# A change to a kernel

A Trainium2 kernel in raw Bass. Each change is traced through the code before it is run; then its result is given, and at the end why.

## The inputs

The reference program's inputs, by name, type and shape:

~~~text
x: float32 [2, 2048, 512]
ctx_768: float32 [2, 128, 384]
g_xattn: float32 [2]
g_ffn: float32 [2]
L0_xattn_Wq: float32 [512, 512]
L0_xattn_bq: float32 [512]
L0_xattn_Wkv: float32 [1024, 384]
L0_xattn_bkv: float32 [1024]
L0_xattn_Wo: float32 [512, 512]
L0_xattn_bo: float32 [512]
L0_ffn_w_router: float32 [512]
L0_ffn_W_qkv: float32 [1536, 512]
L0_ffn_W_out: float32 [512, 512]
L0_ffn_g1: float32 [512]
L0_ffn_g2: float32 [512]
L0_ffn_W1: float32 [1365, 512]
L0_ffn_W2: float32 [1365, 512]
L0_ffn_W3: float32 [512, 1365]
L1_xattn_Wq: float32 [512, 1024]
L1_xattn_Wk: float32 [384, 1024]
L1_xattn_Wv: float32 [384, 1024]
L1_xattn_Wo: float32 [1024, 512]
L1_xattn_bo: float32 [512]
L1_ffn_w1: float32 [2048, 512]
L1_ffn_conv_w: float32 [2048, 1, 3]
L1_ffn_conv_b: float32 [2048]
L1_ffn_w2: float32 [512, 2048]
~~~

## The kernel

This version passes the check below. Parts that the changes do not touch are left out, as marked.

~~~python
from contextlib import ExitStack, contextmanager
import numpy as np
import concourse.bass as bass
from concourse import mybir
ALU = mybir.AluOpType
ACT = mybir.ActivationFunctionType
AX = mybir.AxisListType
F32 = mybir.dt.float32
F32R = mybir.dt.float32r
BF16 = mybir.dt.bfloat16
I8 = mybir.dt.int8
I32 = mybir.dt.int32
P = 128
NB = 2
S = 2048
D = 512
KD = D // P
CTX = 128
DC = 384
KC = DC // P
H = 16
TILE = 512
# ... lines 23 to 25 left out
HG = 4
GROUPS = H // HG
CAP = 256
HALVES = CAP // P
SEL = NB * CAP
# ... lines 31 to 33 left out
MC = DH2 // P
# ... lines 35 to 42 left out
    def sem(name):
        handles.append(nc.alloc_semaphore(name=prefix + name))
        return handles[-1]
# ... lines 46 to 48 left out
def need(eng, sem, value):
    if not (isinstance(value, int) and value <= 0):
        eng.wait_ge(sem, value)
# ... lines 52 to 71 left out
def constants(nc, ctx, io):
    c = {}
    def sb(name, shape, dt):
        c[name] = ctx.enter_context(nc.sbuf_tensor(name, shape, dt))
        return c[name]
    ident, identb = sb("ident", [P, P], F32), sb("identb", [P, P], BF16)
    ones = sb("ones", [P, P], F32)
    pick = sb("pick", [P, HG, P], BF16)
    half = sb("minus_half", [P, SUB], F32)
    graw, gates = sb("gates_raw", [P, 4], F32), sb("gates", [P, 4], F32)
    made, loaded = ctx.enter_context(nc.semaphore("const_made")), ctx.enter_context(nc.semaphore("gates_loaded"))
# ... lines 83 to 85 left out
        def _(sp):
            for n, name in enumerate(("g_xattn", "g_ffn")):
                sp.dma_start(graw[:, 2 * n:2 * n + 2],
                             io[name].rearrange("(a n) -> a n", a=1).to_broadcast([P, 2])).then_inc(loaded, 16)
# ... lines 90 to 106 left out
        def _(act):
            act.wait_ge(loaded, 32)
            act.activation(gates[:, :], graw[:, :], ACT.Tanh).then_inc(tanhs, 1)
    return c
def context_tensors(nc, ctx, L):
    sb = lambda n, s, d: ctx.enter_context(nc.sbuf_tensor(L["name"] + n, s, d))
    kh, kl = (sb(n, [P, L["inner"] // P, NB, CTX], F32R) for n in ("k_high", "k_low"))
    return kh, kl, sb("V", [P, NB, L["inner"]], F32)
class ContextStage:
    def __init__(self, nc, ctx, sem, io, L, kept_tensors, banks, side=None):
        sb = lambda n, s: ctx.enter_context(nc.sbuf_tensor(L["name"] + n, s, F32, side=side))
        inner, MT = L["inner"], L["inner"] // P
        self.io, self.L, self.banks = io, L, banks
        self.kh, self.kl, self.V = kept_tensors
        self.cT, self.wk, self.wv = sb("ctxT", [P, KC, NB * CTX]), sb("wk", [P, KC, inner]), sb("wv", [P, KC, inner])
        self.kT = sb("kT", [P, MT, NB, CTX])
        if L["bias"]:
            self.bk, self.bv = sb("bk", [P, MT]), sb("bv", [P, inner])
        self.loaded, self.made, self.kept_k, self.kept_v, self.high, self.low = (
            sem("kv_" + n) for n in ("loaded", "made", "kept_k", "kept_v", "high", "low"))
# ... lines 127 to 129 left out
        rows = lambda x: x.rearrange("(k p) n -> p k n", p=P)
        io, L = self.io, self.L
# ... lines 132 to 173 left out
    def keep_v(self, act, parts=None):
# ... lines 175 to 183 left out
NC = S // P
def chosen_tensors(nc, ctx):
    sb = lambda n, s, d=F32: ctx.enter_context(nc.sbuf_tensor("S_" + n, s, d, side="right"))
# ... lines 187 to 193 left out
def narrow_attention(nc, io, cst, L, chosen):
    dh, inner = L["dh"], L["inner"]
    QT = inner // P
    name = L["name"]
    scale = float(dh) ** -0.5
# ... lines 199 to 202 left out
    with stage_semaphores(nc, name) as sem, ExitStack() as ctx, ExitStack() as main:
        sb = lambda n, s, d=F32: main.enter_context(nc.sbuf_tensor(name + n, s, d))
# ... lines 205 to 219 left out
        kh, kl, V = context_tensors(nc, main, L)
        wqh, wql = sb("wq_high", [P, KD, inner], F32R), sb("wq_low", [P, KD, inner], F32R)
        bq, bo = sb("bq", [P, QT]), sb("bo", [P, D])
        X = sb("x", [P, SUB, D])
        xt = [sb(f"xT{i}", [P, KD, P]) for i in range(2)]
        xh, xl = sb("xT_high", [P, KD, TILE], F32R), sb("xT_low", [P, KD, TILE], F32R)
        qh, ql = sb("q_high", [P, QT, TILE], F32R), sb("q_low", [P, QT, TILE], F32R)
        oT = [sb("oT0", [P, QT, TILE]), oT_last]
        wq = oT_last[:, :, :].rearrange("p q n -> p (q n)").rearrange("p (k n) -> p k n", k=KD)
        pr = sb("probs", [P, HG, TILE])
        rz = sb("rz", [P, TILE])
        stats, mv = sb("stats", [P, SUB, BN]), sb("mv", [P, SUB, 2])
        var, rstd = sb("var", [P, SUB]), sb("rstd", [P, SUB])
        mx = sb("mx", [P, SUB, HG])
        m2 = sb("m2", [P, SUB, P], BF16)
        mT = sb("mT", [P, TILE], BF16)
# ... lines 236 to 244 left out
        OB = ctx.enter_context(nc.psum_tensor(name + "OB", [P, TILE], F32))
        ZB = ctx.enter_context(nc.psum_tensor(name + "ZB", [P, TILE], F32))
# ... lines 247 to 252 left out
        w_in, b_in, k_in = sem("w_in"), sem("b_in"), sem("rank_consts_in")
# ... lines 254 to 256 left out
        wo_ok, bo_ok, m2z = sem("wo_scaled"), sem("bo_scaled"), sem("m2_zeroed")
# ... lines 258 to 260 left out
        m_mm, m_mx, m_hi, m_lo, m_tr, m_te = (sem(n) for n in (
            "m_scores", "m_max", "m_hi", "m_lo", "m_transposed", "mT_ready"))
        s_mm, s_ex = sem("s_made"), sem("probs_ready")
        z_mm, pv, z_r, o_ok = sem("z_made"), sem("pv_made"), sem("rz_ready"), sem("oT_ready")
# ... lines 265 to 272 left out
        part, ranked, hots, found, id_kept, id_ok = (sem(n) for n in (
# ... lines 274 to 320 left out
        def normalise(act, s):
            q = chunk_at(s, ROUTE)
            if q is not None:
# ... lines 324 to 328 left out
                act.activation(N2[n % 2][:, c, :], R[n % 2][:, c, :], ACT.Identity, bias=shift[:, c:c + 1],
                               scale=rstd2[:, c:c + 1]).then_inc(p_xn, 1)
        def add_gated(act, s):
            q = chunk_at(s, ROUTE)
            if q is not None:
                (n, c), k = divmod(q, SUB), q + 1
                act.wait_ge(p_sh, 3 * k)
                act.wait_ge(p_xn, k)
                act.wait_ge(p_st, k)
                act.activation(R[n % 2][:, c, :], R[n % 2][:, c, :], ACT.Identity, bias=offset[:, c:c + 1],
                               scale=gain[:, c:c + 1]).then_inc(p_done, 1)
# ... lines 340 to 445 left out
        def choose(dve, s):
            for b in range(NB):
                cols, end = slice(b * NC, (b + 1) * NC), NC * (b + 1)
# ... lines 449 to 474 left out
        block = main.enter_context(nc.Block())
        @block.sync
        def _(sp):
            rows = lambda x: x.rearrange("(k p) n -> p k n", p=P)
# ... lines 479 to 503 left out
        def _(pool):
# ... lines 505 to 510 left out
            def low_x(n, c):
                pool.wait_ge(x_hi, SUB * n + c + 1)
                pool.tensor_tensor(xl[:, :, c * P:(c + 1) * P], xt[c % 2][:, :, :], xh[:, :, c * P:(c + 1) * P].bitcast(F32),
                                   ALU.subtract).then_inc(x_lo, 1)
# ... lines 515 to 543 left out
        def _(act):
            def keep_xT(n, c):
                act.wait_ge(x_tr, SUB * n + c + 1)
                need(act, x_lo, SUB * n + c - 1)
                act.activation(xt[c % 2][:, :, :], TX[:, :, :], ACT.Copy).then_inc(x_te, 1)
# ... lines 549 to 551 left out
                act.activation(xh[:, :, c * P:(c + 1) * P], xt[c % 2][:, :, :], ACT.Copy).then_inc(x_hi, 1)
            def keep_mT(k):
                act.wait_ge(m_tr, k + 1)
                act.activation(mT[:, :], mps, ACT.Copy).then_inc(m_te, 1)
            def keep_q(n, m, bank=PJ):
                act.wait_ge(q_mm, QT * n + m + 1)
                act.activation(qh[:, m, :], bank[:, :], ACT.Identity, bias=bq[:, m:m + 1]).then_inc(q_hi, 1)
            def guess_rz(k):
                need(act, o_ok, k - 1)
                act.wait_ge(z_mm, k)
                act.activation(rz[:, :], ZB[:, :], ACT.Ln).then_inc(z_ln, 1)
                act.wait_ge(z_ln, k)
                act.activation(rz[:, :], rz[:, :], ACT.Exp, scale=-1.0).then_inc(z_ex, 1)
# ... lines 565 to 567 left out
            act.wait_ge(w_in, 32)
            for k in range(KD):
                act.activation(wqh[:, k, :], wq[:, k, :], ACT.Copy).then_inc(wq_hi, 1)
# ... lines 571 to 577 left out
            for k in range(QT):
                act.activation(wo[:, k, :], wo[:, k, :], ACT.Copy, scale=tg).then_inc(wo_ok, 1)
            keep_mT(0)
            for s in range(SLOTS):
                n, j = divmod(s, GROUPS)
                last = n == STEPS - 1
                for g in range(HG):
                    act.wait_ge(s_mm, HG * s + g + 1)
                    act.activation(pr[:, g, :], SC[:, g, :], ACT.Exp, scale=scale).then_inc(s_ex, 1)
                if not last:
                    keep_q(n + 1, j)
                guess_rz(s + 1)
                normalise(act, s)
                turn_x = j == GROUPS - 1 and n + 2 < STEPS
                if turn_x:
                    keep_xT(n + 2, 0)
                    keep_xT(n + 2, 1)
                if s + 1 < SLOTS:
                    keep_mT(s + 1)
# ... lines 597 to 606 stand in the diff
            def transpose_x(n, c):
                pe.wait_ge(ln_x, SUB * n + c + 1)
                need(pe, x_te, SUB * n + c)
                if c == 0:
                    need(pe, fin, SUB * (n - 3) + SUB - 1)
                for k in range(KD):
                    mm = pe.transpose(TX[:, k, :], X[:, c, k * P:(k + 1) * P], ident[:, :])
                mm.then_inc(x_tr, 1)
            def project_q(n, m, bank=PJ, banks=1):
                pe.wait_ge(x_hi, SUB * (n + 1))
                pe.wait_ge(x_lo, SUB * (n + 1))
                need(pe, q_ev, QT * n + m + 1 - banks)
                for k in range(KD):
                    for w, x in ((wqh, xh), (wql, xh), (wqh, xl)):
                        mm = pe.matmul(bank[:, :], w[:, k, m * P:(m + 1) * P], x[:, k, :],
                                       start=k == 0 and x is xh and w is wqh, stop=k == KD - 1 and x is xl)
                mm.then_inc(q_mm, 1)
            def scores_for_max(s):
                n, j = divmod(s, GROUPS)
                pe.wait_ge(q_ev, s + 1)
                for c in range(SUB):
                    toks = slice(c * P, (c + 1) * P)
                    for g, f in heads_of():
                        mm = pe.matmul(SC[:, g, toks], qh[f, j, toks], kh[f, j, n // LAPS, :], start=True, stop=True)
                mm.then_inc(m_mm, 1)
            def turn_maxima(k):
                pe.wait_ge(m_lo, k + 1)
                for c in range(SUB):
                    mm = pe.transpose(mps[:, c * P:(c + 1) * P], m2[:, c, :], cst["identb"][:, :])
                mm.then_inc(m_tr, 1)
            def weigh(s):
                n, j = divmod(s, GROUPS)
                for g in range(HG):
                    v = (HG * j + g) * dh
                    mm = pe.matmul(OB[g * PV:(g + 1) * PV, :], V[:, n // LAPS, v:v + PV], pr[:, g, :],
                                   start=True, stop=True)
                mm.then_inc(pv, 1)
            def rank_free(s):
                need(pe, row_kept, s - ROW + 1)
                need(pe, sum_kept, sum(summed_at(i) is not None for i in range(s + 1)))
# ... lines 647 to 657 left out
            pe.wait_ge(stage.low, 1)
            scores_for_max(0)
            turn_maxima(0)
            for s in range(SLOTS):
# ... lines 662 to 664 left out
                pe.wait_ge(m_te, s + 1)
# ... lines 666 to 669 left out
                for g, f in heads_of():
                    pe.matmul(SC[:, g, :], cst["pick"][f, g, :], mT[f, :], start=False, stop=True).then_inc(s_mm, 1)
# ... lines 672 to 675 left out
                pe.wait_ge(s_ex, HG * (s + 1))
# ... lines 677 to 712 left out
        def _(dve):
# ... lines 714 to 743 left out
            def maxima(k):
                dve.wait_ge(m_mm, k + 1)
                dve.tensor_reduce(mx[:, :, :], SC[:, :, :].rearrange("p g (c x) -> p c g x", x=CTX),
                                  AX.X, ALU.max).then_inc(m_mx, 1)
                dve.wait_ge(m_mx, k + 1)
                need(dve, m_tr, k)
                m = by_slot(m2[:, :, :])
                dve.tensor_copy(m[:, :, :, 0], mx[:, :, :]).then_inc(m_hi, 1)
                dve.wait_ge(m_hi, k + 1)
                dve.tensor_tensor(m[:, :, :, 1], mx[:, :, :], m[:, :, :, 0], ALU.subtract).then_inc(m_lo, 1)
            def divide(s):
                dve.wait_ge(pv, s + 1)
                dve.tensor_tensor(oT[s // GROUPS % 2][:, s % GROUPS, :], OB[:, :], rz[:, :], ALU.mult).then_inc(o_ok, 1)
# ... lines 757 to 791 left out
                def _(sp):
                    stage.load(sp)
                    prefetch(sp)
                    for n in (STEPS - 2, STEPS - 1):
                        store(sp, n)
                    for par in range(2):
                        sp.wait_ge(stored[par], 32 * LAPS)
                @block.gpsimd
                def _(pool):
                    for c in range(SUB):
                        post_scales(pool, STEPS - 1, c)
                    gather(pool, 1)
                    pool.wait_ge(chosen["got"], 16 * 2 * NB * HALVES)
# ... lines 805 to 835 left out
                def _(dve):
                    for s in range(SLOTS, VIRTUAL):
                        add_out(dve, s)
                        score(dve, s)
                        compare(dve, s)
                        choose(dve, s)
                    stage.low_k(dve)
        spare_banks = [SC[:, HG - 1, :], TXF, PJ[:, :]]
        yield finish, spare_banks
def wide_attention(nc, io, cst, L, context=None):
    dh, inner = L["dh"], L["inner"]
    QT = inner // P
# ... lines 848 to 850 left out
    scale = float(dh) ** -0.5
    tg = cst["gates"][:, L["gate"]:L["gate"] + 1]
    with stage_semaphores(nc, name) as sem, ExitStack() as ctx:
        sb = lambda n, s, d=F32: ctx.enter_context(nc.sbuf_tensor(name + n, s, d))
        kh, kl, V = context or context_tensors(nc, ctx, L)
        RING, OT = 2 * QG, QT // QG
# ... lines 857 to 859 left out
        X = sb("x", [P, SUB, D])
# ... lines 861 to 863 left out
        qh, ql = sb("q_high", [P, RING, TILE], F32R), sb("q_low", [P, RING, TILE], F32R)
# ... lines 865 to 868 left out
        oT = sb("oT", [P, 2, 2, OT, TILE], F32R)
        oh, ol = [oT[:, i, 0, :, :] for i in range(2)], [oT[:, i, 1, :, :] for i in range(2)]
        of = sb("o", [P, TILE]) if QG == 1 else None
        pr = sb("probs", [P, HG, TILE])
        rz = sb("rz", [P, TILE])
        stats, mv = sb("stats", [P, SUB, BN]), sb("mv", [P, SUB, 2])
        var, rstd = sb("var", [P, SUB]), sb("rstd", [P, SUB])
        mx = sb("mx", [P, SUB, HG])
        m2 = sb("m2", [P, SUB, P], BF16)
        mT = sb("mT", [P, TILE], BF16)
# ... lines 879 to 899 left out
        OB = ctx.enter_context(nc.psum_tensor(name + "OB", [P, TILE], F32))
        ZB = ctx.enter_context(nc.psum_tensor(name + "ZB", [P, TILE], F32))
# ... lines 902 to 905 left out
        w_in, b_in = sem("w_in"), sem("b_in")
# ... lines 907 to 910 left out
        wo_sc, wo_hi, wo_lo, bo_ok, m2z = (sem(n) for n in ("wo_scaled", "wo_high", "wo_low", "bo_scaled", "m2_zeroed"))
# ... lines 912 to 914 left out
        m_mm, m_mx, m_hi, m_lo, m_tr, m_te = (sem(n) for n in (
            "m_scores", "m_max", "m_hi", "m_lo", "m_transposed", "mT_ready"))
        s_mm, s_ex = sem("s_made"), sem("probs_ready")
        z_mm, pv, z_r = sem("z_made"), sem("pv_made"), sem("rz_ready")
        o_ok, o_hi, o_lo = sem("o_divided"), sem("oT_high"), sem("oT_low")
# ... lines 920 to 943 left out
        block = ctx.enter_context(nc.Block())
# ... lines 945 to 1075 left out
            def keep_mT(k):
                act.wait_ge(m_tr, k + 1)
                act.activation(mT[:, :], mps, ACT.Copy).then_inc(m_te, 1)
# ... lines 1079 to 1156 left out
        def _(pe):
# ... lines 1158 to 1182 left out
            def scores_for_max(n, par, j):
                pe.wait_ge(q_ev, QT * n + QG * (j + 1))
                for t in range(QG):
                    i = QG * j + t
                    for c in range(SUB):
                        toks = slice(c * P, (c + 1) * P)
                        for g, f in heads_of(t):
                            mm = pe.matmul(SC[:, g, toks], qh[f, i % RING, toks], kh[f, i, par, :], start=True, stop=True)
                mm.then_inc(m_mm, 1)
            def turn_maxima(k):
                pe.wait_ge(m_lo, k + 1)
                for c in range(SUB):
                    mm = pe.transpose(mps[:, c * P:(c + 1) * P], m2[:, c, :], cst["identb"][:, :])
                mm.then_inc(m_tr, 1)
            def weigh(n, par, j, t):
                if t:
                    pe.wait_ge(o_lo, QT * n + QG * j + t)
                elif QG > 1:
                    need(pe, o_lo, QT * n + QG * j)
                for g in range(HG):
                    v = (HG * j + g) * dh + t * PV
                    mm = pe.matmul(OB[g * PV:(g + 1) * PV, :], V[:, par, v:v + PV], pr[:, g, :],
                                   start=True, stop=True)
                mm.then_inc(pv, 1)
# ... lines 1207 to 1218 left out
            def step(lap, par):
                n = 2 * lap + par
                first = isinstance(lap, int) and n == 0
                last = is_last(lap, par, 1)
                for j in range(GROUPS):
# ... lines 1224 to 1235 left out
                    units = [] if first and j < 2 or first and QG == 1 else out_units(lap, par, j)
# ... lines 1237 to 1306 left out
        def _(dve):
# ... lines 1308 to 1388 left out
            def maxima(k):
                dve.wait_ge(m_mm, k + 1)
                dve.tensor_reduce(mx[:, :, :], SC[:, :, :].rearrange("p g (c x) -> p c g x", x=CTX),
                                  AX.X, ALU.max).then_inc(m_mx, 1)
                dve.wait_ge(m_mx, k + 1)
                need(dve, m_tr, k)
                m = by_slot(m2[:, :, :])
                dve.tensor_copy(m[:, :, :, :, 0], by_head(mx[:, :, :])).then_inc(m_hi, 1)
                dve.wait_ge(m_hi, k + 1)
                dve.tensor_tensor(m[:, :, :, :, 1], by_head(mx[:, :, :]), m[:, :, :, :, 0], ALU.subtract).then_inc(m_lo, 1)
            def divide(n, par, j, t):
                dve.wait_ge(pv, QT * n + QG * j + t + 1)
                if QG == 1 and j == 0:
                    need(dve, w_mm, UNITS * (n - 1))
                if QG > 1 and t == 0 and j % 2 == 0:
                    need(dve, w_mm, UNITS * n - SUB if j == 0 else UNITS * n)
                if QG == 1:
                    need(dve, o_lo, QT * n + j)
                dve.tensor_tensor(of[:, :] if QG == 1 else OB[:, :], OB[:, :], rz[:, :], ALU.mult).then_inc(o_ok, 1)
# ... lines 1408 to 1420 left out
            def step(lap, par):
                n = 2 * lap + par
                first = isinstance(lap, int) and n == 0
# ... lines 1424 to 1468 left out
def layout(a):
    a = {k: np.asarray(v) for k, v in a.items()}
    c = np.ascontiguousarray
    kv = a["L0_xattn_Wkv"].reshape(H, 2, 32, DC)
# ... lines 1473 to 1487 left out
WP = 16
WH = WP // 2
WW = DH2 * D // P // WH
def weight_buffers(nc, ctx, sem, mean):
    sb = lambda n, s, d=F32: ctx.enter_context(nc.sbuf_tensor("W_" + n, s, d))
    return {"raw": [sb(f"raw{i}", [P, WW]) for i in range(2)], "whole": [sb(f"whole{i}", [P, WW], BF16) for i in range(2)],
            "tot": sb("tot", [P, WP]), "sums": sb("sums", [P, 2]), "inv": sb("inv", [P, 2]), "mean": mean,
            "magic": sb("magic", [P, 1]),
            "loaded": [sem(f"w_loaded{i}") for i in range(2)], "stored": [sem(f"w_stored{i}") for i in range(2)],
            **{n: sem("w_" + n) for n in ("summed", "spread", "folded", "means", "inverse", "rounded", "capped",
                                          "ready", "magic_ok")}}
def load_piece(sp, io, wb, i):
    w, j = wb["raw"][i % 2][:, :], i % WH
    if i < WH:
        parts = DH2 // WW
# ... lines 1503 to 1508 left out
def measure_piece(act, wb, i):
    act.wait_ge(wb["loaded"][i % 2], 16 * (i // 2 + 1))
    need(act, wb["summed"], i - 1)
    act.activation(wb["whole"][i % 2][:, :], wb["raw"][i % 2][:, :], ACT.Abs, accum_out=wb["tot"][:, i:i + 1])\
       .then_inc(wb["summed"], 1)
def weight_means(dve, wb, spread):
    dve.wait_ge(wb["spread"], 1)
    dve.tensor_reduce(wb["sums"][:, :], spread.rearrange("p (w q) -> p w q", w=2), AX.X, ALU.add)\
# ... lines 1517 to 1521 left out
    dve.reciprocal(wb["inv"][:, :], wb["mean"][:, :]).then_inc(wb["inverse"], 1)
def round_piece(act, wb, i):
    act.wait_ge(wb["loaded"][i % 2], 16 * (WH + i // 2 + 1))
    act.activation(wb["raw"][i % 2][:, :], wb["raw"][i % 2][:, :], ACT.Identity, bias=wb["magic"][:, :],
                   scale=wb["inv"][:, i // WH:i // WH + 1]).then_inc(wb["rounded"], 1)
def cap_piece(dve, wb, i):
    raw = wb["raw"][i % 2][:, :]
    dve.wait_ge(wb["rounded"], i + 1)
    dve.tensor_scalar(raw, raw, ROUND, 1.0, ALU.subtract, ALU.min).then_inc(wb["capped"], 1)
    dve.wait_ge(wb["capped"], i + 1)
    if i >= 2:
        dve.wait_ge(wb["stored"][i % 2], 16 * (i // 2))
    dve.tensor_scalar(wb["whole"][i % 2][:, :], raw, -1.0, None, ALU.max).then_inc(wb["ready"], 1)
def store_piece(sp, io, wb, i):
    sp.wait_ge(wb["ready"], i + 1)
    sp.dma_start(io["w1b_d" if i < WH else "w2b_d"][:, i % WH * WW:(i % WH + 1) * WW], wb["whole"][i % 2][:, :])\
      .then_inc(wb["stored"][i % 2], 16)
def choice_layer(nc, io, cst, context, mean, chosen, narrow, finish, banks):
    NS = NB * HALVES
    HD = D // H
    QT = D // P
    scale = float(HD) ** -0.5
    tgf = cst["gates"][:, 2:3]
# ... lines 1545 to 1551 stand in the diff
        def prefetch(sp):
            rows = lambda x: x.rearrange("(k p) n -> p k n", p=P)
            for n, g in enumerate(("g1", "g2")):
                sp.dma_start(gf[:, n, :], io[g].rearrange("(a n) -> a n", a=1).to_broadcast([P, D])).then_inc(w_in, 16)
            sp.dma_start(maskf[:, :, :], io["c_masks"]).then_inc(w_in, 16)
            sp.dma_start(wqkv[:, :, :], rows(io["WqkvT"])).then_inc(w_in, 16)
            sp.dma_start(wout[:, :, :], rows(io["WoutT"])).then_inc(later_in, 16)
        with ExitStack() as early:
# ... lines 1560 to 1567 stand in the diff
        wb = weight_buffers(nc, ctx, sem, mean)
        def norm_dve(dve, x, g, tag, stat, ve, sc, out):
            for n in range(NS):
                dve.tensor_tensor_reduce(hn[:, n, :], x[:, n, :], x[:, n, :], 1.0, 0.0, ALU.mult, ALU.add,
                                         ss[:, n:n + 1]).then_inc(stat, 1)
            dve.wait_ge(stat, NS)
            dve.tensor_scalar(ss[:, :], ss[:, :], 1.0 / D, RMS_EPS, ALU.mult, ALU.add).then_inc(ve, 1)
            dve.wait_ge(sc, 1)
            for n in range(NS):
                dve.scalar_tensor_tensor(out=hn[:, n, :], in0=x[:, n, :], scalar=rs[:, n:n + 1], in1=gf[:, g, :],
                                         op0=ALU.mult, op1=ALU.mult).then_inc(out, 1)
        def norm_pool(pool, ve, sc):
            pool.wait_ge(ve, 1)
            pool.tensor_tensor(rs[:, :], ss[:, :], cst["minus_half"][:, 0:NS], ALU.pow).then_inc(sc, 1)
        def transpose_pe(pe, out, turned):
            pe.wait_ge(out, NS)
            for k in range(KD):
# ... lines 1585 to 1656 stand in the diff
                for i in range(WP):
# ... lines 1658 to 1767 stand in the diff
        stat, ve, sc, out, turned, kept = (sem("3" + n) for n in ("stat", "var", "rstd", "normed", "turned", "hT"))
        with nc.Block() as block:
            @block.sync
            def _(sp):
                full = (MF - 1) * P
                sp.dma_start(w3[:, 0:MF - 1, :], io["W3T"][0:full, :].rearrange("(k p) n -> p k n", p=P))\
                  .then_inc(w3_in, 16)
                sp.dma_start(w3[0:DFF - full, MF - 1, :], io["W3T"][full:DFF, :]).then_inc(w3_in, 16)
                for i in range(2):
                    load_piece(sp, io, wb, i)
            @block.tensor
            def _(pe):
                pe.matmul(PS[:, 0, 0:WP], cst["ones"][:, :], wb["tot"][:, :], start=True, stop=True)\
                  .then_inc(wb["spread"], 1)
                pe.wait_ge(later_in, 48)
                for n in range(NS):
                    for k in range(KD):
                        mm = pe.matmul(PS[:, 4 + n, :], hT[:, k, n * P:(n + 1) * P], wout[:, k, :],
                                       start=k == 0, stop=k == KD - 1)
                    mm.then_inc(made, 1)
                transpose_pe(pe, out, turned)
            @block.vector
            def _(dve):
                weight_means(dve, wb, PS[:, 0, 0:WP])
                for n in range(NS):
                    dve.wait_ge(made, n + 1)
                    dve.tensor_tensor(xs[:, n, :], PS[:, 4 + n, :], xs[:, n, :], ALU.add).then_inc(added, 1)
                    dve.scalar_tensor_tensor(out=base[:, n, :], in0=PS[:, 4 + n, :], scalar=tgf, in1=base[:, n, :],
                                             op0=ALU.mult, op1=ALU.add).then_inc(based, 1)
                dve.wait_ge(added, NS)
                norm_dve(dve, xs, 1, "3", stat, ve, sc, out)
            @block.gpsimd
            def _(pool):
                norm_pool(pool, ve, sc)
                pool.memset(wb["magic"][:, :], ROUND).then_inc(wb["magic_ok"], 1)
            @block.scalar
            def _(act):
                for k in range(KD):
                    act.wait_ge(turned, k + 1)
                    act.activation(hT[:, k, :], PS[:, k, :], ACT.Copy).then_inc(kept, 1)
        made1, made2, silu, gated, made3, summed, put = (sem("4" + n) for n in (
            "gate_made", "up_made", "silu", "gated", "down_made", "summed", "scattered"))
        with ExitStack() as c4:
            sg = c4.enter_context(nc.sbuf_tensor("C_silu", [P, 2, SEL], F32))
            with nc.Block() as block:
                @block.sync
                def _(sp):
                    for i in range(WP):
                        store_piece(sp, io, wb, i)
                        if i + 2 < WP:
                            load_piece(sp, io, wb, i + 2)
                    for i in range(2):
                        sp.wait_ge(wb["stored"][i], 16 * WP // 2)
# ... lines 1821 to 1840 left out
                def _(act):
                    for m in range(MF):
                        w = min(P, DFF - m * P)
                        act.wait_ge(made1, m + 1)
                        if m >= 2:
                            act.wait_ge(gated, m - 1)
                        act.activation(sg[0:w, m % 2, :], PS[0:w, m % 2, :], ACT.Silu).then_inc(silu, 1)
                        for i in range(m * WP // MF, (m + 1) * WP // MF):
                            round_piece(act, wb, i)
# ... lines 1850 to 1864 left out
                def _(pool):
                    for n in range(NS):
                        pool.wait_ge(summed, n + 1)
                        pool.indirect_dma_start(io["x1_d"], bass.IndirectOffsetOnAxis(ap=idx[:, n:n + 1], axis=0),
                                                base[:, n, :], None).then_inc(put, 16)
                    pool.wait_ge(put, 16 * NS)
# ... lines 1871 to 1881 left out
def ternary_layer(nc, io, cst, mean):
    tg = cst["gates"][:, 3:4]
    with stage_semaphores(nc, "E_") as sem, ExitStack() as ctx:
        sb = lambda n, s, d=F32: ctx.enter_context(nc.sbuf_tensor("E_" + n, s, d))
# ... lines 1886 to 1893 left out
        rsq, rsh, hh = sb("rs_q", [2 * STEPS, 1]), sb("rs_halo", [P, 2 * STEPS]), sb("hh", [P, MC, 2 * STEPS])
# ... lines 1895 to 1917 left out
        sp_mm, q8, qb, o_mm, o_ok = sem("ru_spread"), sem("y_int8"), sem("y_bf16"), sem("out_made"), sem("out_added")
# ... lines 1919 to 1926 left out
        block = ctx.enter_context(nc.Block())
# ... lines 1928 to 1971 left out
        def _(pe):
            identb, ident = cst["identb"], cst["ident"]
# ... lines 1974 to 2072 left out
        def _(act):
# ... lines 2074 to 2076 left out
            def to_bf16(n, c):
                act.wait_ge(q8, SUB * n + c + 1)
                need(act, o_mm, SUB * (n - 1) + c + 1)
                toks = slice(c * P, (c + 1) * P)
                act.activation(yb[:, :, toks], y8[:, :, toks], ACT.Copy).then_inc(qb, 1)
            def products(n, p):
# ... lines 2083 to 2085 left out
                act.activation(U[i % 2][:, 1, :], hs[i % NBUF][:, 1, 1:TILE + 1], ACT.Copy,
                               scale=cw[:, 2 * p + 1, 1:2]).then_inc(co, 1)
# ... lines 2088 to 2090 left out
                act.activation(Y[n % 2][:, 2 * p, :], hs[i % NBUF][:, 0, 0:TILE], ACT.Copy,
                               scale=cw[:, 2 * p, 0:1]).then_inc(tl, 1)
# ... lines 2093 to 2201 left out
        cst = constants(nc, ctx, io)
# ... lines 2203 to 2205 left out
        finish, banks = narrow.enter_context(narrow_attention(nc, io, cst, LAYER0, chosen))
# ... lines 2207 to 2216 left out
    arrays, io = {}, {}
# ... lines 2218 to 2220 left out
        io[name] = nc.dram_tensor(f"in_{name}", a.shape, mybir.dt.from_np(a.dtype), kind="ExternalInput").ap()
# ... lines 2222 to 2224 left out
        io[name] = nc.dram_tensor(name, shape, dt, kind="Internal").ap()
# ... lines 2226 to 2229 left out
~~~

## The check

Each version is built for the chip and then run in the instruction-level simulator with its race detector on. The run must end, and the outputs must be finite and agree with the reference within bounds. A version can fail by a data race, a semaphore race, a deadlock, NaN or inf, wrong values, a read of memory that it has not written, or a refusal by the build. The simulator fills memory that was never written with NaN and refuses most reads of bytes that still belong to an earlier tile.

## Change 1, to the kernel above

~~~diff
--- before.py
+++ after.py
@@ -597,10 +597,10 @@
                 keep_row(act, s)
                 keep_sums(act, s)
                 keep_found(act, s)
-                add_gated(act, s)
                 if turn_x:
                     keep_xT(n + 2, 2)
                     keep_xT(n + 2, 3)
+                add_gated(act, s)
         @block.tensor
         def _(pe):
             ident = cst["ident"]
@@ -1545,7 +1545,9 @@
     with stage_semaphores(nc, "C_") as sem, ExitStack() as ctx:
         sb = lambda n, s, d=F32: ctx.enter_context(nc.sbuf_tensor("C_" + n, s, d))
         idx, xs, base = (chosen[n] for n in ("idx", "xs", "base"))
-        wqkv, wout = sb("wqkv", [P, KD, 3 * D]), sb("wout", [P, KD, D])
+        with ExitStack() as raw:
+            wqkv = raw.enter_context(nc.sbuf_tensor("C_wqkv", [P, KD, 3 * D], F32))
+        wl, wout = sb("wqkv_low", [P, KD, 3 * D], F32R), sb("wout", [P, KD, D])
         gf = sb("g_rows", [P, 2, D])
         maskf, mask = sb("maskf", [P, 2, P]), sb("mask", [P, 2, P], BF16)
         w_in, later_in = sem("weights_in"), sem("later_weights_in")
@@ -1560,8 +1562,13 @@
             stage = ContextStage(nc, early, sem, io, LAYER1, context, banks)
             finish(stage, prefetch)
         narrow.close()
+        with ExitStack() as split:
+            wh = split.enter_context(nc.sbuf_tensor("C_wqkv_high", [P, KD, 3 * D], F32R))
         w1, w2 = sb("w1", [P, KD, DFF]), sb("w2", [P, KD, DFF])
-        hn, hT = sb("hn", [P, NS, D]), sb("hT", [P, KD, SEL])
+        hn = sb("hn", [P, NS, D])
+        with ExitStack() as split:
+            hh = split.enter_context(nc.sbuf_tensor("C_hT_high", [P, KD, SEL], F32R))
+        hT = sb("hT", [P, KD, SEL])
         ss, rs = sb("ss", [P, NS]), sb("rs", [P, NS])
         PS = ctx.enter_context(nc.psum_tensor("C_PS", [P, 8, TILE], F32))
         w3_in = sem("w3_in")
@@ -1585,72 +1592,97 @@
                 for n in range(NS):
                     mm = pe.transpose(PS[:, k, n * P:(n + 1) * P], hn[:, n, k * P:(k + 1) * P], cst["ident"][:, :])
                 mm.then_inc(turned, 1)
-        stat, ve, sc, out, turned, kept = (sem("1" + n) for n in ("stat", "var", "rstd", "normed", "turned", "hT"))
-        made, ev, q_low, kz_zero = sem("qkv_made"), sem("qkv_kept"), sem("q_low"), sem("kz_zeroed")
+        stat, ve, sc, out, turned, h_hi, h_lo = (sem("1" + n) for n in (
+            "stat", "var", "rstd", "normed", "turned", "hT_high", "hT_low"))
+        made, ev, low, w_hi, w_lo = (sem("qkv_" + n) for n in ("made", "kept", "low", "w_high", "w_low"))
         attn = ctx.enter_context(ExitStack())
         sb2 = lambda n, s, d=F32: attn.enter_context(nc.sbuf_tensor("C_" + n, s, d))
-        qh, ql = sb2("q_high", [P, QT, SEL], F32R), sb2("q_low", [P, QT, SEL], F32R)
-        kv = sb2("kv", [P, 2 * QT, SEL])
-        kT, V = kv[:, 0:QT, :], kv[:, QT:2 * QT, :]
-        kzh, kzl = ([sb2(f"kz_{n}{i}", [P, HG, CAP], F32R) for i in range(2)] for n in ("high", "low"))
+        qkh, qkl = sb2("qk_high", [P, 2 * QT, SEL], F32R), sb2("qk_low", [P, 2 * QT, SEL], F32R)
+        V = sb2("v", [P, NS, D])
+        with ExitStack() as split:
+            hl = split.enter_context(nc.sbuf_tensor("C_hT_low", [P, KD, SEL], F32R))
+        parts = [(slice(0, KD), slice(m * P, (m + 1) * P)) for m in range(2 * QT)]
+        parts += [(slice(k, k + 1), slice(2 * D, 3 * D)) for k in range(KD)]
+        parts_after = lambda n: [n + 2] if n + 2 < 2 * QT else range(2 * n - 4, 2 * n - 2) if n < 2 * QT else ()
+        parts_for = lambda n: n + 1 if n < 2 * QT else len(parts)
         with nc.Block() as block:
-            @block.sync
-            def _(sp):
-                for w, n in ((w1, "W1T"), (w2, "W2T")):
-                    sp.dma_start(w[:, :, :], io[n].rearrange("(k p) n -> p k n", p=P)).then_inc(later_in, 16)
             @block.vector
             def _(dve):
+                def low_w(i):
+                    k, cols = parts[i]
+                    dve.wait_ge(w_hi, i + 1)
+                    dve.tensor_tensor(wl[:, k, cols], wqkv[:, k, cols], wh[:, k, cols].bitcast(F32), ALU.subtract)\
+                       .then_inc(w_lo, 1)
+                def low_qk(n):
+                    dve.wait_ge(ev, n + 1)
+                    dve.tensor_tensor(qkl[:, n, :], PS[:, n % 8, :], qkh[:, n, :].bitcast(F32), ALU.subtract)\
+                       .then_inc(low, 1)
                 dve.wait_ge(w_in, 16 * 4)
                 norm_dve(dve, xs, 0, "1", stat, ve, sc, out)
+                for i in range(2):
+                    low_w(i)
                 dve.tensor_copy(mask[:, :, :], maskf[:, :, :]).then_inc(ve, 1)
-                for n in range(QT):
-                    dve.wait_ge(ev, n + 1)
-                    dve.tensor_tensor(ql[:, n, :], PS[:, n, :], qh[:, n, :].bitcast(F32), ALU.subtract)\
-                       .then_inc(q_low, 1)
+                for k in range(KD):
+                    dve.wait_ge(h_hi, k + 1)
+                    dve.tensor_tensor(hl[:, k, :], PS[:, k, :], hh[:, k, :].bitcast(F32), ALU.subtract).then_inc(h_lo, 1)
+                for n in range(2 * QT):
+                    for i in parts_after(n):
+                        low_w(i)
+                    low_qk(n)
             @block.gpsimd
             def _(pool):
                 norm_pool(pool, ve, sc)
-                for part in (*kzh, *kzl):
-                    pool.memset(part[:, :, :].bitcast(F32), 0.0).then_inc(kz_zero, 1)
             @block.tensor
             def _(pe):
                 pe.wait_ge(w_in, 16 * 4)
                 transpose_pe(pe, out, turned)
                 for n in range(3 * QT):
-                    pe.wait_ge(kept, KD)
+                    pe.wait_ge(h_lo, KD)
+                    pe.wait_ge(w_lo, parts_for(n))
                     if n >= 8:
                         pe.wait_ge(ev, n - 7)
-                        pe.wait_ge(q_low, min(n - 7, QT))
+                        pe.wait_ge(low, n - 7)
+                    c = n - 2 * QT
+                    cols = slice(n * P, (n + 1) * P) if c < 0 else slice(2 * D, 3 * D)
                     for k in range(KD):
-                        if n < 2 * QT:
-                            mm = pe.matmul(PS[:, n % 8, :], wqkv[:, k, n * P:(n + 1) * P], hT[:, k, :],
-                                           start=k == 0, stop=k == KD - 1)
-                        else:
-                            c = n - 2 * QT
-                            mm = pe.matmul(PS[:, n % 8, :], hT[:, k, c * P:(c + 1) * P], wqkv[:, k, 2 * D:3 * D],
-                                           start=k == 0, stop=k == KD - 1)
+                        for t, (w, h) in enumerate(((wh[:, k, cols], hh), (wl[:, k, cols], hh), (wh[:, k, cols], hl))):
+                            x = h[:, k, :] if c < 0 else h[:, k, c * P:(c + 1) * P]
+                            w, x = (w, x) if c < 0 else (x, w)
+                            mm = pe.matmul(PS[:, n % 8, :], w, x, start=(k, t) == (0, 0), stop=(k, t) == (KD - 1, 2))
                     mm.then_inc(made, 1)
             @block.scalar
             def _(act):
+                def high_w(i):
+                    k, cols = parts[i]
+                    act.activation(wh[:, k, cols], wqkv[:, k, cols], ACT.Copy).then_inc(w_hi, 1)
+                act.wait_ge(w_in, 16 * 4)
+                for i in range(2):
+                    high_w(i)
                 for k in range(KD):
                     act.wait_ge(turned, k + 1)
-                    act.activation(hT[:, k, :], PS[:, k, :], ACT.Copy).then_inc(kept, 1)
+                    act.activation(hh[:, k, :], PS[:, k, :], ACT.Copy).then_inc(h_hi, 1)
                 for n in range(3 * QT):
+                    for i in parts_after(n):
+                        high_w(i)
                     act.wait_ge(made, n + 1)
-                    out = qh[:, n, :] if n < QT else kv[:, n - QT, :]
-                    act.activation(out, PS[:, n % 8, :], ACT.Copy).then_inc(ev, 1)
+                    act.activation(qkh[:, n, :] if n < 2 * QT else V[:, n - 2 * QT, :], PS[:, n % 8, :], ACT.Copy)\
+                       .then_inc(ev, 1)
         units = [(b, j) for b in range(NB) for j in range(QT)]
         W = CAP + P
         oT = hT
         mx, m2 = sb2("mx", [P, HALVES, HG]), sb2("m2", [P, HALVES, P], BF16)
-        mT, pr, rz = sb2("mT", [P, CAP], BF16), sb2("pr", [P, HG, W]), sb2("rz", [P, CAP])
-        names = ("kz_high", "kz_low", "m_scores", "m_max", "m_hi", "m_lo", "m_turned", "mT_ready", "s_made", "probs",
-                 "pv", "rz", "oT", "m2_zeroed")
-        kz_h, kz_l, m_mm, m_mx, m_hi, m_lo, m_tr, m_te, s_mm, s_ex, pv, z_r, o_ok, m2z = (sem("2" + n) for n in names)
-        OB, ZB, MB = PS[:, 4, 0:CAP], PS[:, 4, CAP:2 * CAP], 5
+        mT, rz = sb2("mT", [P, CAP], BF16), sb2("rz", [P, CAP])
+        pr = [sb2(f"pr{i}", [P, HG, W]) for i in range(2)]
+        names = ("m_scores", "m_max", "m_hi", "m_lo", "m_turned", "mT_ready", "s_made", "probs", "pv", "rz", "oT", "m2_zeroed")
+        m_mm, m_mx, m_hi, m_lo, m_tr, m_te, s_mm, s_ex, pv, z_r, o_ok, m2z = (sem("2" + n) for n in names)
+        MB = HG
+        spare = PS[:, MB:MB + HG, W:W + P]
+        OB, ZB = spare[:, 0:HALVES, :], spare[:, HALVES:HG, :]
         mps = PS[:, MB, 0:CAP // 2].bitcast(BF16)
         up, lo = mask[:, 0, :], mask[:, 1, :]
         rows = lambda g: slice(g * HD, (g + 1) * HD)
+        keys = lambda k, g, j, b, h: k[rows(g), QT + j, b * CAP + h.start:b * CAP + h.stop]
+        first, second, both = slice(0, P), slice(P, CAP), slice(0, CAP)
         with nc.Block() as block:
             @block.sync
             def _(sp):
@@ -1658,110 +1690,111 @@
                     if i >= 2:
                         sp.wait_ge(wb["summed"], i - 1)
                     load_piece(sp, io, wb, i)
+                    if i == 3:
+                        for w, n in ((w1, "W1T"), (w2, "W2T")):
+                            sp.dma_start(w[:, :, :], io[n].rearrange("(k p) n -> p k n", p=P)).then_inc(later_in, 16)
             @block.tensor
             def _(pe):
                 identb = cst["identb"]
                 def scores_for_max(n):
                     b, j = units[n]
-                    q, k = qh[:, j, b * CAP:(b + 1) * CAP], kzh[n % 2]
-                    pe.wait_ge(kz_h, HG * (n + 1))
-                    pe.matmul(PS[:, MB, :].rearrange("p (g x) -> p g x", g=HG), q[:, 0:P], k[:, :, 0:P],
-                              start=True, stop=False)
+                    asks = lambda g, h: qkh[rows(g), j, b * CAP + h.start:b * CAP + h.stop]
                     for g in range(HG):
-                        pe.matmul(PS[:, MB, g * P:(g + 1) * P], identb[:, :], up, start=False, stop=g == HG - 1)
-                    for i in range(2):
-                        pe.matmul(PS[:, MB + 1 + i, :], q[:, P:CAP], k[:, 2 * i:2 * i + 2, :].rearrange("p g x -> p (g x)"),
-                                  start=True, stop=False)
-                        for g in range(2):
-                            mm = pe.matmul(PS[:, MB + 1 + i, g * CAP + P:(g + 1) * CAP], identb[:, :], up,
-                                           start=False, stop=g == 1)
+                        pe.matmul(PS[:, MB + g, 0:P], asks(g, first), keys(qkh, g, j, b, first), start=True, stop=False)
+                    for g in range(HG):
+                        pe.matmul(PS[:, MB + g, 0:P], identb[:, :], up, start=False, stop=True)
+                    for g in range(HG):
+                        pe.matmul(PS[:, MB + g, P:W], asks(g, second), keys(qkh, g, j, b, both), start=True, stop=False)
+                    for g in range(HG):
+                        mm = pe.matmul(PS[:, MB + g, CAP:W], identb[:, :], up, start=False, stop=True)
                     mm.then_inc(m_mm, 1)
-                scores_for_max(0)
-                for n, (b, j) in enumerate(units):
-                    k = (kzh[n % 2], kzl[n % 2])
-                    toks = slice(b * CAP, (b + 1) * CAP)
-                    late = slice(b * CAP + P, (b + 1) * CAP)
+                def turn_maxima(n):
                     pe.wait_ge(m_lo, n + 1)
                     for h in range(HALVES):
                         mm = pe.transpose(mps[:, h * P:(h + 1) * P], m2[:, h, :], identb[:, :])
                     mm.then_inc(m_tr, 1)
+                def scores(n):
+                    b, j = units[n]
                     pe.wait_ge(m_te, n + 1)
-                    pe.wait_ge(kz_l, HG * (n + 1))
                     need(pe, s_ex, HG * n)
-                    for g in range(HG):
-                        for kp, qp, start in ((k[0], qh, True), (k[1], qh, False), (k[0], ql, False)):
-                            pe.matmul(PS[:, g, 0:CAP], kp[:, g, 0:P], qp[:, j, toks], start=start, stop=False)
-                        pe.matmul(PS[:, g, 0:CAP], cst["pick"][:, g, :], mT[:, :], start=False, stop=False)
-                        pe.matmul(PS[:, g, 0:P], identb[:, :], lo, start=False, stop=True)
-                        for kp, qp, start in ((k[0], qh, True), (k[1], qh, False), (k[0], ql, False)):
-                            pe.matmul(PS[:, g, CAP:W], kp[:, g, P:CAP], qp[:, j, late], start=start, stop=False)
-                        pe.matmul(PS[:, g, CAP:W], cst["pick"][:, g, :], mT[:, P:CAP], start=False, stop=False)
-                        pe.matmul(PS[:, g, CAP:W], identb[:, :], lo, start=False, stop=True).then_inc(s_mm, 1)
+                    for cols, h, asked in ((slice(0, CAP), first, both), (slice(CAP, W), second, second)):
+                        for kp, qp, start in ((qkh, qkh, True), (qkl, qkh, False), (qkh, qkl, False)):
+                            for g in range(HG):
+                                pe.matmul(PS[:, g, cols], keys(kp, g, j, b, h),
+                                          qp[rows(g), j, b * CAP + asked.start:b * CAP + asked.stop], start=start, stop=False)
+                        for g in range(HG):
+                            pe.matmul(PS[:, g, cols], cst["pick"][rows(g), g, :], mT[rows(g), asked], start=False, stop=False)
+                        for g in range(HG):
+                            mm = pe.matmul(PS[:, g, cols.start:cols.start + P], identb[:, :], lo, start=False, stop=True)
+                            if h is second:
+                                mm.then_inc(s_mm, 1)
+                def weigh(n):
+                    b, j = units[n]
+                    pe.wait_ge(s_ex, HG * (n + 1))
+                    need(pe, o_ok, n)
+                    p = pr[n % 2]
+                    for out, lhs in ((ZB, lambda f, h: cst["ones"][:, 0:HD]), (OB, lambda f, h: V[:, b * HALVES + h, f])):
+                        f = [slice((j * HG + g) * HD, (j * HG + g + 1) * HD) for g in range(HG)]
+                        for g in range(HG):
+                            pe.matmul(out[rows(g), 0, :], lhs(f[g], 0), p[:, g, 0:P], start=True, stop=True)
+                        for g in range(HG):
+                            pe.matmul(out[rows(g), 1, :], lhs(f[g], 0), p[:, g, P:CAP], start=True, stop=False)
+                            mm = pe.matmul(out[rows(g), 1, :], lhs(f[g], 1), p[:, g, CAP:W], start=False, stop=True)
+                    mm.then_inc(pv, 1)
+                scores_for_max(0)
+                turn_maxima(0)
+                for n in range(len(units)):
+                    scores(n)
                     if n + 1 < len(units):
                         scores_for_max(n + 1)
-                    pe.wait_ge(s_ex, HG * (n + 1))
-                    need(pe, o_ok, n)
-                    for out, lhs in ((ZB, lambda f, h: cst["ones"][:, 0:HD]), (OB, lambda f, h: V[:, b * HALVES + h, f])):
-                        for g in range(HG):
-                            f = slice((j * HG + g) * HD, (j * HG + g + 1) * HD)
-                            pe.matmul(out[rows(g), :], lhs(f, 0), pr[:, g, 0:CAP], start=True, stop=True)
-                            mm = pe.matmul(out[rows(g), P:CAP], lhs(f, 1), pr[:, g, CAP:W], start=False, stop=True,
-                                           skip_group_check=True)
-                    mm.then_inc(pv, 1)
+                    if n:
+                        weigh(n - 1)
+                    if n + 1 < len(units):
+                        turn_maxima(n + 1)
+                weigh(len(units) - 1)
             @block.scalar
             def _(act):
-                def split_k(n):
-                    b, j = units[n]
-                    for g in range(HG):
-                        act.activation(kzh[n % 2][rows(g), g, :], kT[rows(g), j, b * CAP:(b + 1) * CAP], ACT.Copy)\
-                           .then_inc(kz_h, 1)
-                split_k(0)
-                split_k(1)
-                for n in range(len(units)):
+                def keep_mT(n):
                     act.wait_ge(m_tr, n + 1)
                     act.activation(mT[:, :], mps, ACT.Copy).then_inc(m_te, 1)
+                keep_mT(0)
+                for n in range(len(units)):
                     for g in range(HG):
                         act.wait_ge(s_mm, HG * n + g + 1)
-                        need(act, pv, n)
-                        act.activation(pr[:, g, :], PS[:, g, 0:W], ACT.Exp, scale=scale).then_inc(s_ex, 1)
-                    if n + 2 < len(units):
-                        split_k(n + 2)
-                    for i in range(n * WP // len(units), (n + 1) * WP // len(units)):
+                        need(act, pv, n - 1)
+                        act.activation(pr[n % 2][:, g, :], PS[:, g, 0:W], ACT.Exp, scale=scale).then_inc(s_ex, 1)
+                    for i in range(2 * n, 2 * n + 2):
+                        if i % 2 and n + 1 < len(units):
+                            keep_mT(n + 1)
                         measure_piece(act, wb, i)
-            @block.gpsimd
-            def _(pool):
-                for n, (b, j) in enumerate(units):
-                    if n >= 2:
-                        pool.wait_ge(s_mm, HG * (n - 1))
-                    for g in range(HG):
-                        pool.wait_ge(kz_h, HG * n + g + 1)
-                        need(pool, kz_l, HG * n + g)
-                        pool.tensor_tensor(kzl[n % 2][rows(g), g, :], kT[rows(g), j, b * CAP:(b + 1) * CAP],
-                                           kzh[n % 2][rows(g), g, :].bitcast(F32), ALU.subtract).then_inc(kz_l, 1)
             @block.vector
             def _(dve):
                 def maxima(n):
                     dve.wait_ge(m_mm, n + 1)
-                    dve.tensor_reduce(mx[:, 0, :], PS[:, MB, :].rearrange("p (g x) -> p g x", g=HG), AX.X, ALU.max)\
-                       .then_inc(m_mx, 1)
-                    dve.tensor_reduce(mx[:, 1, :], PS[:, MB + 1:MB + 3, :].rearrange("p i (g x) -> p (i g) x", x=CAP),
-                                      AX.X, ALU.max).then_inc(m_mx, 1)
+                    dve.tensor_reduce(mx[:, 0, :], PS[:, MB:MB + HG, 0:P], AX.X, ALU.max).then_inc(m_mx, 1)
+                    dve.tensor_reduce(mx[:, 1, :], PS[:, MB:MB + HG, P:W], AX.X, ALU.max).then_inc(m_mx, 1)
                     dve.wait_ge(m_mx, 2 * n + 2)
                     need(dve, m_tr, n)
                     d = m2[:, :, :].rearrange("p h (g x) -> p h g x", g=HG)
                     dve.tensor_copy(d[:, :, :, 0], mx[:, :, :]).then_inc(m_hi, 1)
                     dve.wait_ge(m_hi, n + 1)
                     dve.tensor_tensor(d[:, :, :, 1], mx[:, :, :], d[:, :, :, 0], ALU.subtract).then_inc(m_lo, 1)
+                def divide(n):
+                    b, j = units[n]
+                    halves = lambda x: x.rearrange("p (h x) -> p h x", h=HALVES)
+                    dve.wait_ge(pv, n + 1)
+                    dve.reciprocal(halves(rz[:, :]), ZB).then_inc(z_r, 1)
+                    dve.wait_ge(z_r, n + 1)
+                    dve.tensor_tensor(halves(oT[:, j, b * CAP:(b + 1) * CAP]), OB, halves(rz[:, :]), ALU.mult).then_inc(o_ok, 1)
                 dve.memset(m2[:, :, :], 0.0).then_inc(m2z, 1)
                 dve.wait_ge(m2z, 1)
                 maxima(0)
-                for n, (b, j) in enumerate(units):
+                for n in range(len(units)):
                     if n + 1 < len(units):
                         maxima(n + 1)
-                    dve.wait_ge(pv, n + 1)
-                    dve.reciprocal(rz[:, :], ZB).then_inc(z_r, 1)
-                    dve.wait_ge(z_r, n + 1)
-                    dve.tensor_tensor(oT[:, j, b * CAP:(b + 1) * CAP], OB, rz[:, :], ALU.mult).then_inc(o_ok, 1)
+                    if n:
+                        divide(n - 1)
+                divide(len(units) - 1)
         attn.close()
         w3, gT = sb("w3", [P, MF, D]), sb("gated_rows", [P, MF, SEL])
         made, added, based = sem("o_made"), sem("o_added"), sem("o_based")
~~~

### Trace

1. Hunks in order.
 - `add_gated(act, s)` moves behind `keep_xT(n + 2, 2)` and `keep_xT(n + 2, 3)`. It touches R and p_done.
 - `wqkv` is opened and closed at once, then `wl` of the same size is allocated. `wh` is closed before `w1`, `w2`. `hh` is closed before `hT`.
 - The projection block becomes three F32R products, with h_hi, h_lo, w_hi, w_lo, ev and low, on banks 0 to 7.
 - `qkh`, `qkl`, `V` and the closed `hl` replace qh, ql, kv and kz. `pr` is doubled.
 - `OB` and `ZB` become columns 384 to 511 of banks 4 to 7, and `MB = HG` is 4.
 - W1T and W2T load in the attention block. PE, ACT and DVE are pipelined by one unit; the Pool body is gone.

2. Does moving `add_gated` close a cycle? It still waits for p_sh, p_xn and p_st. The two `keep_xT` calls wait for x_tr, which needs ln_x and x_te. Whether DVE's ln_x awaits p_done lies in left-out lines, so no cycle shows in print.

3. Do `wqkv` and `wl` collide? Both take 4·1536·4 = 24576 bytes, so with stack allocation they share addresses. `low_w(i)` reads `wqkv[:, k, cols]` and writes `wl[:, k, cols]` at the same elements, behind `dve.wait_ge(w_hi, i + 1)`. ACT's read of that part has then finished. Parts 0 to 7 cover columns 0 to 1023 and parts 8 to 11 cover 1024 to 1535, one k each. No part overwrites another's raw weights.

4. Part counts. `parts_after(0)` = [2], `parts_after(5)` = [7], `parts_after(6)` = 8, 9, `parts_after(7)` = 10, 11, later ones empty. With the first two, the total is 12. PE at n=0 needs w_lo 1. At n=2 it needs 3, which DVE makes in trip 0 before `low_qk(0)`. At n=8 it needs 12, made in trip 7 before `low_qk(7)`. ACT issues the matching `high_w` before each `made` wait. There is no cycle.

5. Banks in that block. h_lo ≥ 4 follows every ACT and DVE read of the transposes. At n=8 PE waits for ev 1 and low 1; at n=11 for ev 4 and low 4. Bank n%8 is free of both readers. The ev and low increments cover all they must.

6. Other aliases. `hh` (8192 bytes) lies under `hT`, which is first written as oT in the next block. `hl` lies under mx, m2, mT, rz and pr, also used only in the next block. `wh` lies under w1 and perhaps w2; their DMAs moved to the next block. The Block boundary separates all three. later_in still reaches 48 before its wait. In attn, the old 48 KiB plus about 8 KiB becomes 40 KiB plus about 14 KiB, so space shrinks.

7. Removed Pool work: kz_h, kz_l and kz_zero lose every wait together with their increments. The row slices `rows(g)` are 32 partitions at 32g for both matmul operands, so the zero-padded keys are no longer needed. Row tiles g = 0 to 3 write separate banks, which fits the row-tile warning of the Trainium skill's PSUM page. `pick[rows(g), g, :]` with `mT[rows(g), asked]` keeps the two maxima entries of head g.

8. Values for unit 0. `scores` writes keys by queries: columns 0:256 are first keys with all queries, 256:384 second keys with second queries, `lo` on each diagonal block. `weigh` gives half 0 from `p[:, g, 0:P]`, and half 1 from `P:CAP` with V half 0 plus `CAP:W` with V half 1. The max matmuls take 0:128 and 128:384 with `up` on 0:128 and 256:384. The mathematics holds. Each later start=True clears only bits of finished sums.

9. Deadlock in attention, trip n=1: PE runs scores(1), needing m_te 2 and s_ex 4; then scores_for_max(2), weigh(0) and turn_maxima(2). ACT makes s_ex 5 to 8, measures piece 2, then keep_mT(2). DVE runs maxima(2), then divide(0). The last trip ends with weigh(7) and divide(7). pr[n%2] is guarded by `need(act, pv, n - 1)`. Every wait is reachable.

10. Now bank sharing, n=1. `scores_for_max(2)` ends with m_mm = 3. DVE then passes `dve.wait_ge(m_mm, n + 1)` in maxima(2) and reads `PS[:, MB:MB + HG, 0:P]` and `P:W`: banks 4 to 7, all quadrants. PE's next instruction stream is weigh(0). Its waits are `s_ex` ≥ 4, already met by `need(pe, s_ex, HG * n)` in scores(1), and `need(pe, o_ok, 0)`, which is nothing. PE therefore writes ZB in banks 6, 7 and OB in banks 4, 5. Is there any wait on m_mx or m_lo before that? Only `turn_maxima`, which comes after weigh, has one. The columns are disjoint (0:384 against 384:512), but the banks and quadrants are the same.

11. The same at n=4: weigh(3) needs s_ex 16, met by scores(4), and o_ok 3 from divide(2), which DVE issued before maxima(5). Again nothing orders weigh(3) against maxima(5). The Trainium skill's PSUM page states that a TensorE write and a VectorE read of one bank and quadrant at once is a collision even at disjoint columns, and asks for semaphores by bank.

12. A second place: after weigh(0), pv = 1 lets divide(0) read OB in banks 4 and 5, while PE's `turn_maxima(2)` needs only m_lo 3 and transposes into bank 4, columns 0:128. ACT's keep_mT(2) reads bank 4 next, also unordered with divide(0). The replaced code kept OB and ZB in bank 4 and maxima in banks 5 to 7, so these pairs are new.

13. Weighing. Numbers, waits, aliases and space hold up in the printed lines. The unordered same-bank pairs of steps 10 to 12 remain, the first being weigh(0) against maxima(2). Addresses do not overlap, so the failure depends on the check counting a bank conflict, which its rules list as a race. The forecast is a data race through a PSUM bank conflict, with a pass as the main alternative.

Verdict before the run: it fails with a data race (chance of passing: 45 in 100).

### Result

The version failed with a data race.

~~~text
PsumBankConflict: PSUM bank conflict (core 0): DVE READ(C_PS) and the earlier PE WRITE(C_PS) both use PSUM bank 6, partitions 0-31, and nothing orders them: the earlier instruction is PE instruction #2731 and engine DVE is only synchronized with PE instructions through #2730.
Prior Instruction I-6696 :  PE Matmult wait:S[C_2probs]>=4 out=[dt.float32@C_PS_set+3456:[[4096, 32], [1, 128]]] in=[dt.float32@C_pr0_set:[[1536, 128], [1, 128]], dt.float32@ones_set:[[128, 128], [1, 32]]] start_tensor_calc=True stop_tensor_calc=True tile_size=(128, 32) tile_position=(0, 0) 
Current Instruction I-7424 : DVE TensorReduce wait:S[C_2m_scores]>=3 out=[dt.float32@C_mx_set:[[8, 128], [1, 4]]] in=[dt.float32@C_PS_set+2048:[[4096, 128], [512, 4], [1, 128]]] op=AluOpType.max axis=AxisListType.X  update:S[C_2m_max]++1
~~~

## Trying a fix

Step 10 found it: PE #2731 is the first ZB matmul of weigh(0), C_PS+3456, bank 6; I-7424 is the first reduction of maxima(2). weigh needs a wait on m_mx; step 12's pairs need turn_maxima to await o_ok, which also orders divide(n - 2) before scores_for_max(n + 1).

~~~diff
--- before.py
+++ after.py
@@ -1711,4 +1711,5 @@
                 def turn_maxima(n):
                     pe.wait_ge(m_lo, n + 1)
+                    need(pe, o_ok, n - 1)
                     for h in range(HALVES):
                         mm = pe.transpose(mps[:, h * P:(h + 1) * P], m2[:, h, :], identb[:, :])
@@ -1733,4 +1734,5 @@
                     pe.wait_ge(s_ex, HG * (n + 1))
                     need(pe, o_ok, n)
+                    pe.wait_ge(m_mx, 2 * min(n + 3, len(units)))
                     p = pr[n % 2]
                     for out, lhs in ((ZB, lambda f, h: cst["ones"][:, 0:HD]), (OB, lambda f, h: V[:, b * HALVES + h, f])):
~~~

In trip n, weigh(n - 1) now follows both reductions of maxima(n + 1), at m_mx 2(n + 2), capped at 16. turn_maxima(n + 1) follows divide(n - 1), at o_ok n, so keep_mT and the next scores_for_max do too. DVE issues maxima before divide, so no cycle arises. No space changes. The remaining risk is a later fault that the stop at unit 2 hid. Chance of passing: 86 in 100.

The patched version passed the check.

The run confirms that no fault the check sees is left. The patch cures this one: both waits order real accesses to shared banks (not run on a chip). The layout and the pipeline by one unit stay; given up is the overlap of `weigh(n - 1)` with `maxima(n + 1)` and of `divide(n - 1)` with `turn_maxima(n + 1)` and `keep_mT(n + 1)`. No run tested the o_ok wait alone, so its need rests on the code.

## Why change 1 failed

The deciding rule is from the Trainium skill's PSUM page: engines are kept apart by bank × quadrant, not by address. If the two accesses overlap in time on trn2, the page gives `PSUM_COLLISION`, status 1004 and mostly wrong reads even at disjoint columns, so the fault is real on a chip. Before the change, sums had bank 4 and maxima banks 5 to 7.

The trace in hindsight. The forecast of a data race was right, though it left 45 in 100 for a pass. Step 10 decided it, and it holds.

One clause of step 13 does not hold: it says that the check's rules list a bank conflict as a race, but the check as printed names only data races and semaphore races and never mentions PSUM banks. Step 13's doubt, whether a conflict at disjoint columns counts, is settled: it does.

Step 12's pairs were not reported, since the run stopped first; the patched version orders them. The trace left out one more pair, `divide(n - 2)` against `scores_for_max(n + 1)`, which the same wait orders.

Step 2 rested on left-out lines around ln_x, and step 7 on the unprinted contents of `pick`. The patched version keeps both pieces, and the check raised nothing there.

To carry over. When PSUM results move into spare columns of banks that another engine reads, and the engines are pipelined by one unit, look for waits that order every two accesses by different engines to one bank and 32-partition quadrant, two reads included, even where columns are disjoint.
